# A change to a kernel

A Trainium2 kernel in raw Bass for eight cores. Each change is traced through the code before it is run; then its result is given, and at the end why.

## The inputs

From the reference program:

~~~python
kernel_name = 'mk_prb_d1_jaxref_1024_84a341'
def setup_inputs(seed: int = 0):
    np.random.seed(seed)
    _w = jnp.asarray
    def _L0_attn_setup():
        import jax, jax.numpy as jnp
        import numpy as np
        SCALE = 1024 ** (-0.5)
        key = jax.random.key(seed)
        ks = jax.random.split(key, 5)
        b, s, d = (4, 4096, 1024)
        x = jax.random.normal(ks[0], (b, s, d), dtype=jnp.float32)
        w_std = (2.0 / (d + d)) ** 0.5
        Wq = jax.random.normal(ks[1], (d, d), dtype=jnp.float32) * w_std
        Wk = jax.random.normal(ks[2], (d, d), dtype=jnp.float32) * w_std
        Wv = jax.random.normal(ks[3], (d, d), dtype=jnp.float32) * w_std
        Wr = jax.random.normal(ks[4], (d, d), dtype=jnp.float32) * w_std
        return {'x': x, 'Wq': Wq, 'Wk': Wk, 'Wv': Wv, 'Wr': Wr}
    _L0_attn_in = _L0_attn_setup()
    def _L0_ffn_setup():
        import jax, jax.numpy as jnp
        import numpy as np
        HIDDEN = 1024
        INNER = 4096
        def _weight_quant(w):
            scale = 1.0 / jnp.clip(jnp.mean(jnp.abs(w)), 1e-05)
            wq = jnp.clip(jnp.round(w * scale), -1.0, 1.0) / scale
            return w + jax.lax.stop_gradient(wq - w)
        def _act_quant(x):
            scale = 127.0 / jnp.clip(jnp.max(jnp.abs(x), axis=-1, keepdims=True), 1e-05)
            xq = jnp.clip(jnp.round(x * scale), -128.0, 127.0) / scale
            return x + jax.lax.stop_gradient(xq - x)
        def _bitlinear(x, w):
            return jnp.einsum('bsi,oi->bso', _act_quant(x), _weight_quant(w))
        key = jax.random.key(seed)
        k0, k1, k2, k3 = jax.random.split(key, 4)
        x = jax.random.normal(k0, (4, 2048, HIDDEN), dtype=jnp.float32)
        w_gate = jax.random.normal(k1, (INNER, HIDDEN), dtype=jnp.float32) / np.sqrt(HIDDEN)
        w_up = jax.random.normal(k2, (INNER, HIDDEN), dtype=jnp.float32) / np.sqrt(HIDDEN)
        w_down = jax.random.normal(k3, (HIDDEN, INNER), dtype=jnp.float32) / np.sqrt(INNER)
        return {'x': x, 'w_gate': w_gate, 'w_up': w_up, 'w_down': w_down}
    _L0_ffn_in = _L0_ffn_setup()
    _d = {
        "L0_attn_x": _L0_attn_in["x"],
        "L0_attn_Wq": _L0_attn_in["Wq"],
        "L0_attn_Wk": _L0_attn_in["Wk"],
        "L0_attn_Wv": _L0_attn_in["Wv"],
        "L0_attn_Wr": _L0_attn_in["Wr"],
        "L0_ffn_w_gate": _L0_ffn_in["w_gate"],
        "L0_ffn_w_up": _L0_ffn_in["w_up"],
        "L0_ffn_w_down": _L0_ffn_in["w_down"],
    }
    _x0 = _d["L0_attn_x"]
    _d["L0_attn_x"] = jax.random.normal(jax.random.fold_in(jax.random.key(seed), 1), (16, 2048, 1024), dtype=_x0.dtype)
    del _x0
    return _d
~~~

## The kernel

This version passes the check below. Parts that the changes do not touch are left out, as marked.

~~~python
import numpy as np
import concourse.bass as bass
import concourse.mybir as mybir
from concourse.bass_utils import run_bass_kernel_spmd
from contextlib import ExitStack
F32 = mybir.dt.float32
BF16 = mybir.dt.bfloat16
FP16 = mybir.dt.float16
FP8 = mybir.dt.float8e4
I32 = mybir.dt.int32
I16 = mybir.dt.int16
AF = mybir.ActivationFunctionType
# ... lines 13 to 15 left out
S = 2048
D = 1024
I = 4096
TP = 128
NTB = S // TP
NT = B * NTB
NP = NT // 2
ND = 4
FPAIR = ND // 2
SCALE = float(D) ** -0.5
# ... lines 26 to 31 stand in the diff
bn mv ln rstd xn16 tn xnT
# ... lines 33 to 46 stand in the diff
    x_h = nc.dram_tensor("x", [NT * TP, D], F32, kind="ExternalInput").ap()
    wq_h = nc.dram_tensor("wq", [D, D], F32, kind="ExternalInput").ap()
    wk_h = nc.dram_tensor("wk", [D, D], F32, kind="ExternalInput").ap()
    wvT_h = nc.dram_tensor("wvT", [D, D], F32, kind="ExternalInput").ap()
    wr_h = nc.dram_tensor("wr", [D, D], F32, kind="ExternalInput").ap()
    wgT_h = nc.dram_tensor("wgT", [D, I], F32, kind="ExternalInput").ap()
    wuT_h = nc.dram_tensor("wuT", [D, I], F32, kind="ExternalInput").ap()
    wdT_h = nc.dram_tensor("wdT", [I, D], F32, kind="ExternalInput").ap()
    y_h = nc.dram_tensor("y", [NT * TP, D], F32, kind="ExternalOutput").ap()
    hq_h = nc.dram_tensor("hq_s", [NT * TP, I], FP16, kind="Internal").ap()
    wd_s = nc.dram_tensor("wd_s", [128, 7 * 16 * 512], FP8, kind="Internal").ap()
    def sb(name, shape, dtype, off_kb):
        return nc.alloc_sbuf_tensor_at(name, shape, dtype, offset=int(off_kb * KB)).ap()
    def cut(ap, n, size):
        return [ap[:, i * size:(i + 1) * size] for i in range(n)]
# ... lines 62 to 74 left out
    cgu = sb("cgu", [128, 2 * NT], F32, 4.71875)
# ... lines 76 to 79 left out
    pneg, psum_, prec, xmax, xinv, xsc = [column(n, 5 + i) for i, n in enumerate(
        ("pneg", "psum_", "prec", "xmax", "xinv", "xsc"))]
# ... lines 82 to 84 left out
    wu8 = sb("wu8", [128, 8 * I], FP8, 40.25)
    gB11, gB21, gB22, gB12 = cut(wg8, 4, 8192)
    wq_sb = sb("wq_sb", [128, 8 * D], BF16, 40.25)
    xn16 = cut(sb("xn16", [128, 2 * D], BF16, 56.25), 2, D)
# ... lines 89 to 94 stand in the diff
    wring = cut(sb("wring", [128, 8 * D], F32, 152.25), 8, D)
    wring += cut(sb("wring2", [128, 3 * D], F32, 60.25), 3, D)
    xring = cut(sb("xring", [128, 4 * D], F32, 184.25), 4, D)
# ... lines 98 to 100 left out
    w2 = cut(sb("w2", [128, 2 * D], BF16, 210.25), 2, D)
    h_sb = cut(sb("h_sb", [128, 2 * I], F32, 136.25), 2, I)
    hq = cut(sb("hq", [128, 4 * D], FP16, 168.25), 4, D)
    g_sb = cut(sb("g_sb", [128, 4 * 512], F32, 176.25), 4, 512)
    ge = sb("ge", [128, 512], F32, 200.25)
    xi = cut(sb("xi", [128, 2 * D], FP16, 202.25), 2, D)
    xset = [sb("xset0", [128, 4 * D], FP16, 214.25), sb("xset1", [128, 4 * D], FP16, 206.25)]
# ... lines 108 to 117 left out
    xnr = cut(sb("xnr", [128, 2 * D], BF16, 202.25), 2, D)
    xt = cut(sb("xt", [128, 4 * D], BF16, 206.25), 4, D)
    P01 = nc.alloc_psum_tensor("P01", [128, D], F32).ap()
    P23 = nc.alloc_psum_tensor("P23", [128, D], F32).ap()
    P45 = nc.alloc_psum_tensor("P45", [128, D], F32).ap()
# ... lines 123 to 129 left out
    def half(ap, i):
        return ap[:, i * 512:(i + 1) * 512]
    def blk(ap, k):
        return ap[:, k * 128:(k + 1) * 128]
    def col(ap, t):
        return ap[:, t:t + 1]
    def on_slot(n, t):
        return 16 * (t // n + 1)
    def in_blocks(ap, n):
        return ap.rearrange("p (k r) -> p k r", k=n)
    bank11, bank12, bank21 = half(P01, 0), half(P01, 1), half(P23, 0)
    bankE, bankB = half(P45, 0), P6f
    side = [half(P23, 1), half(P45, 1), P7f]
    def rounded_through(t):
        if t < 2:
# ... lines 145 to 153 stand in the diff
        return (("rndg", "rndu")[n // 32], n % 32)
    def piece_order():
        out = [("wq", k) for k in range(8)]
# ... lines 157 to 169 left out
    PIECES = piece_order()
    POS = {p: i for i, p in enumerate(PIECES)}
# ... lines 172 to 180 left out
    def piece_src(p):
        kind, k = p
        if kind == "wq":
            return wq_h[(k % 8) * 128:(k % 8 + 1) * 128, :]
        if kind == "wk":
            return wk_h[(k % 8) * 128:(k % 8 + 1) * 128, :]
        w = wgT_h if kind in ("absg", "rndg") else wuT_h
        return w[(k % 8) * 128:(k % 8 + 1) * 128, (k // 8) * D:(k // 8 + 1) * D]
    def piece_freed(p):
        kind, k = p
        return {"wq": ("cv_wq", k + 1), "wk": ("cv_wk", k + 1),
# ... lines 192 to 202 stand in the diff
    JOINT += [("wq", k) for k in range(8)] + [("wr", 8 + k) for k in range(8)]
    JOINT += [("wq", 8 + k) for k in range(8)]
# ... lines 205 to 213 left out
    def joint_at(p):
        i = JPOS[p]
# ... lines 216 to 222 stand in the diff
    HI = {key: i + 1 for i, key in enumerate(chunks)}
    NUP = len(chunks) - 8 * ND
# ... lines 225 to 231 stand in the diff
    QI = {key: i for i, key in enumerate(pieces)}
    def stored(t):
# ... lines 234 to 256 left out
    with ExitStack() as stack:
        M = {n: stack.enter_context(nc.semaphore(n)) for n in EVENTS}
        block = stack.enter_context(nc.Block())
        def sync_prog(e):
            pos = [0]
            def pieces_through(p):
                while pos[0] <= POS[p]:
                    i = pos[0]
                    if BEFORE[i] >= 0:
                        name, value = piece_freed(PIECES[BEFORE[i]])
                        e.wait_ge(M[name], value)
                    e.dma_start(out=wring[SLOT[i]], in_=piece_src(PIECES[i])).then_inc(
                        M["w_ld%d" % SLOT[i]], 16)
                    pos[0] += 1
            def x_again(t):
                if t >= 4:
                    e.wait_ge(M["xv"], t - 3)
# ... lines 274 to 280 stand in the diff
                if t in (2, 3):
                    e.wait_ge(M["k_sum"], NT)
                elif 4 <= t < 8:
                    e.wait_ge(M["gu"], 16 * (p - 1))
                elif t >= 8:
                    e.wait_ge(M["up"], 16 * (p - 1 - FPAIR))
                out = xset[p % 2][:, (t % 2) * D:(t % 2 + 1) * D]
                e.dma_start_transpose(out=in_blocks(out, 8), in_=xi[t % 2]).then_inc(
                    M["xiT%d" % (t % 2)], 16)
            def down_piece(j):
                if j >= 4:
                    name, value = dpiece_freed(j - 4)
                    e.wait_ge(M[name], value)
                elif j == 0:
                    e.wait_ge(M["k"], 24)
                e.dma_start(out=dring[j % 4], in_=dpiece(j)).then_inc(M["d_ld%d" % (j % 4)], 16)
            def hq_store(t, c):
                n = QI[(t, c)]
                e.wait_ge(M["hq"], n + 1)
                e.dma_start(out=halves(hq_h[rows(t), :], c), in_=in_blocks(hq[n % 4], 2)).then_inc(
                    M["hq_st%d" % (n % 4)], 16)
# ... lines 302 to 309 left out
            def hidden_load(t):
                p, i = divmod(t, 2)
                for name, value in stored(t):
# ... lines 313 to 319 stand in the diff
                    e.wait_ge(M["dP3"], p - 1)
                e.dma_start_transpose(out=in_blocks(hrow[p % 2][i], 32), in_=hq_h[rows(t), :]).then_inc(
                    M["hqT%d" % (2 * (p % 2) + i)], 16)
            def x_rest(t):
                if t >= 4:
                    e.wait_ge(M["y_st%d" % (t % 4)], on_slot(4, t - 4))
# ... lines 326 to 332 stand in the diff
                    e.wait_ge(M["mix"], 2 * (t - 3))
                elif t == 0:
# ... lines 335 to 340 stand in the diff
            pieces_through(rounded(rounded_through(27) - 1))
# ... lines 342 to 356 stand in the diff
                for t in (2 * p + 4, 2 * p + 5):
                    if t < NT:
                        x_again(t)
                for c in range(4):
# ... lines 361 to 363 left out
                    for t, cc in quantised_beside(p, c):
                        hq_store(t, cc)
                    if 32 + n + 4 < 64:
                        down_piece(32 + n + 4)
# ... lines 368 to 378 left out
            e.wait_ge(M["up"], NUP)
# ... lines 380 to 397 left out
        def gpsimd_prog(e):
            e.iota(iotat[:], [[1, 128]], channel_multiplier=-1,
                   allow_small_or_imprecise_dtypes=True).then_inc(M["iota"], 1)
            for n in range(16):
                b, k = divmod(n, 8)
                slot, sem, value = piece_at(("wk", n))
                e.wait_ge(M[sem], value)
                e.wait_ge(M["gq"], b + 1)
                if b:
# ... lines 407 to 412 stand in the diff
                e.tensor_tensor(t1, b12, b11, ALU.subtract,
                                saturate=False).then_inc(M["dT"], 1)
                e.tensor_tensor(t3, b22, b12, ALU.subtract,
                                saturate=False).then_inc(M["dT"], 1)
                e.wait_ge(M["dT"], 4 * k + 1)
                e.tensor_tensor(t2, b22, t1, ALU.subtract,
                                saturate=False).then_inc(M["dT"], 1)
                e.wait_ge(M["dT"], 4 * k + 3)
                e.tensor_tensor(nt4, b21, t2, ALU.subtract,
                                saturate=False).then_inc(M["dT"], 1)
        def vector_prog(e):
# ... lines 424 to 428 left out
            def moments(t):
                xb = xring[t % 4]
                e.wait_ge(M["x_ld%d" % (t % 4)], on_slot(4, t))
                for i in range(2):
                    e.bn_stats(bnst[t % 2][:, 6 * i:6 * i + 6], half(xb, i)).then_inc(M["bn"], 1)
                e.wait_ge(M["bn"], 2 * t + 2)
                e.bn_aggr(mv[:, 2 * t:2 * t + 2], bnst[t % 2]).then_inc(M["mv"], 1)
            def normalise(t):
# ... lines 437 to 439 left out
                e.tensor_scalar(xn16[t % 2], xring[t % 4], col(mv, 2 * t), col(rstd, t),
                                ALU.subtract, ALU.mult).then_inc(M["xn16"], 1)
# ... lines 442 to 461 left out
            def key_weighted(t):
# ... lines 463 to 465 left out
                if t >= 2:
                    e.wait_ge(M["k_sum"], t - 1)
                else:
                    e.wait_ge(M["q_sum"], NT)
                e.scalar_tensor_tensor(w2[t % 2], pair[t % 2][:], col(prec, t), e_sb[:],
                                       ALU.mult, ALU.mult).then_inc(M["p_w2"], 1)
# ... lines 472 to 481 left out
            def ternary(n):
                kind, k = rounded(n)
                slot, _, _ = piece_at((kind, k))
                kk, cq = k % 8, k // 8
                if kind == "rndg":
                    b = ((0, 3), (1, 2))[kk // 4][cq // 2]
                    c = b * 8192 + (kk % 4) * 2048 + (cq % 2) * D
                    home = wg8[:, c:c + D]
                else:
                    home = wu8[:, kk * I + cq * D:kk * I + (cq + 1) * D]
                    if k == 0:
                        e.wait_ge(M["cv_wk"], 16)
                e.wait_ge(M["t_round"], n + 1)
                e.tensor_scalar(home, slot.bitcast(I32), 1.0, -1.0, ALU.min, ALU.max,
                                saturate=False).then_inc(M["tern"], 1)
            def key_total(b):
                e.wait_ge(M["gk_mm"], b + 1)
                e.tensor_scalar_mul(gkcol[:, 8 * b:8 * b + 8], P6f[:, 0:8],
# ... lines 500 to 506 stand in the diff
                e.wait_ge(M["xn"], t + 1)
                e.reduce_max(col(xmax, t), xring[t % 4], axis=AX.X,
                             apply_absolute_value=True).then_inc(M["xm"], 1)
            def rows_scale(t):
                e.wait_ge(M["xm"], t + 1)
                e.tensor_scalar(col(xinv, t), col(xmax, t), 1e-5, 1.0 / 127.0, ALU.max,
                                ALU.mult).then_inc(M["xinv"], 1)
                e.wait_ge(M["xinv"], t + 1)
                e.reciprocal(col(xsc, t), col(xinv, t)).then_inc(M["xs"], 1)
                e.tensor_scalar_mul(cgu[:, 2 * t:2 * t + 2], wmean[:, 0:2],
                                    col(xinv, t)).then_inc(M["cgu"], 1)
            def rows_whole(t):
                e.wait_ge(M["xv"], t + 1)
                e.tensor_copy(xi[t % 2], xi[t % 2].bitcast(I16)).then_inc(M["xi"], 1)
            def row_sums(p):
                a11, a12, a21, a22, s1, s2, s3, s4 = [xpart(p, i) for i in range(8)]
                n = 4 * (p - FPAIR)
                for i in range(2):
                    e.wait_ge(M["xiT%d" % i], on_slot(2, 2 * p + i))
                e.tensor_tensor(s1, a21, a22, ALU.add).then_inc(M["xS"], 1)
                e.tensor_tensor(s3, a11, a21, ALU.subtract).then_inc(M["xS"], 1)
                e.wait_ge(M["xS"], n + 1)
# ... lines 529 to 556 stand in the diff
            for k in range(4):
                query_in(k)
            normalise(1)
# ... lines 560 to 573 left out
            def ternaries(count):
                for n in range(done[0], count):
                    ternary(n)
                done[0] = max(done[0], count)
            for t in range(NT):
# ... lines 579 to 583 left out
                ternaries(rounded_through(t - 1))
                key_weighted(t)
                ternaries(rounded_through(t) - 1)
                if t == 10:
# ... lines 588 to 601 stand in the diff
                if t >= ND:
                    e.wait_ge(M["up"], n - 8 * ND)
                if t >= 2:
                    e.wait_ge(M["hv"], QI[(t - 2, jj % 4)] + 1)
                e.scalar_tensor_tensor(h_sb[t % 2][:, jj * 512:(jj + 1) * 512], bank,
                                       col(cgu, 2 * t + 1), g, ALU.mult,
                                       ALU.mult).then_inc(M["h"], 1)
            def hidden_max(t, c):
                e.wait_ge(M["h"], max(HI[(t, c)], HI[(t, c + 4)]))
                i = 4 * (t % 2) + c
                e.tensor_reduce(hm8[:, i:i + 1], halves(h_sb[t % 2], c), axis=AX.XY, op=ALU.max,
# ... lines 613 to 619 stand in the diff
                                ALU.mult).then_inc(M["hinv"], 1)
                e.wait_ge(M["hinv"], t + 1)
                e.reciprocal(col(hsc, t), col(hinv, t)).then_inc(M["hs"], 1)
            def hidden_whole(t, c):
# ... lines 624 to 637 stand in the diff
                        rows_max(t + 2)
# ... lines 639 to 646 stand in the diff
                    row_sums(FPAIR)
                    weight_sum(2)
                    weight_mean(2)
                hidden_scale(t)
            def down_cap(i):
# ... lines 652 to 657 left out
                e.tensor_scalar(out, in_blocks(dring[i % 4].bitcast(I32), 2), 1.0, -1.0, ALU.min,
                                ALU.max, saturate=False).then_inc(M["dcap"], 1)
            def gate_sum(p, c, event, bank, product, slot):
                n = 4 * (p - FPAIR) + c + 1
                e.wait_ge(M["gE"], n)
                e.wait_ge(M[product], n)
                e.tensor_tensor(g_sb[slot], bank, ge[:], ALU.add).then_inc(M[event], 1)
            for p in range(FPAIR, NP):
                t0, t1 = 2 * p, 2 * p + 1
# ... lines 667 to 707 left out
            def hidden_sums(p):
                a11, a12, a21, a22, s1, s2 = [hpart(p, i) for i in range(6)]
                for i in range(2):
                    e.wait_ge(M["hqT%d" % (2 * (p % 2) + i)], on_slot(2, p))
                if p == 0:
                    e.wait_ge(M["h"], len(chunks))
                e.tensor_tensor(s1, a21, a22, ALU.add).then_inc(M["dS"], 1)
                e.wait_ge(M["dS"], 3 * p + 1)
                e.tensor_tensor(a21, a11, a21, ALU.subtract).then_inc(M["dS"], 1)
                e.tensor_tensor(s2, s1, a11, ALU.subtract).then_inc(M["dS"], 1)
            def hidden_sum4(p):
                e.wait_ge(M["dP1"], p + 1)
                e.wait_ge(M["dS"], 3 * p + 3)
# ... lines 721 to 727 stand in the diff
                    e.wait_ge(M["xiT%d" % t], on_slot(2, NT - 2 + t))
                e.tensor_scalar(xnr[t % 2], xring[t % 4], col(mv, 2 * t), col(rstd, t),
                                ALU.subtract, ALU.mult).then_inc(M["xnr"], 1)
                e.tensor_scalar_mul(col(cdv, t), col(hinv, t), wmean[:, 2:3]).then_inc(M["cd"], 1)
            def add_part(key, bank, event, p):
# ... lines 733 to 735 left out
                e.wait_ge(M["xnr"], t + 1)
# ... lines 737 to 741 left out
            def add_mix(t, i):
                n = 2 * t + i
                e.wait_ge(M["mix"], n + 1)
# ... lines 745 to 799 left out
        def scalar_prog(e):
# ... lines 801 to 822 left out
            def key_exp(t):
                e.wait_ge(M["p_max"], t + 1)
                if t >= 1:
                    e.wait_ge(M["p_w2"], t)
# ... lines 827 to 830 left out
            def query_total(b):
                e.wait_ge(M["q_sum"], NTB * (b + 1))
# ... lines 833 to 835 left out
            def key_row(b):
                e.wait_ge(M["k_sum"], NTB * (b + 1))
                e.copy(key_home[b][0:1, :], P45[0:1, :]).then_inc(M["gk_row"], 1)
            def sum_abs(kind, n):
                name = ("wabs_g", "wabs_u", "wabs_d")[kind]
                if kind < 2:
                    slot, sem, value = piece_at((("absg", "absu")[kind], n))
                else:
                    slot, sem, value = dring[n % 4], "d_ld%d" % (n % 4), 16 * (n // 4 + 1)
                e.wait_ge(M[sem], value)
                if last_abs[0]:
                    e.wait_ge(M[last_abs[0][0]], last_abs[0][1])
                e.activation(junk[:], slot, AF.Abs,
                             accum_out=col(wsum, 32 * kind + n)).then_inc(M[name], 1)
                last_abs[0] = (name, n + 1)
            def round_piece(n):
                slot, sem, value = piece_at(rounded(n))
                e.wait_ge(M["ws_inv"], n // 32 + 1)
                e.wait_ge(M[sem], value)
                e.activation(slot.bitcast(I32), slot, AF.Copy,
                             scale=col(winv, n // 32)).then_inc(M["t_round"], 1)
            def rows_up(t):
                e.wait_ge(M["xs"], t + 1)
                if t >= 2:
                    e.wait_ge(M["xiT%d" % (t % 2)], on_slot(2, t - 2))
                elif t == 0:
                    e.wait_ge(M["cv_wk"], 16)
                e.activation(xi[t % 2].bitcast(I16), xring[t % 4], AF.Copy,
                             scale=col(xsc, t)).then_inc(M["xv"], 1)
# ... lines 865 to 876 left out
            for t in range(NT):
# ... lines 878 to 886 left out
                sum_abs(0, t)
                if 3 <= t < 31 and t % 2 == 1:
                    sum_abs(1, (t - 3) // 2)
            for t in range(NT):
# ... lines 891 to 895 left out
                if t < 9:
                    sum_abs(1, 14 + 2 * t)
# ... lines 898 to 905 stand in the diff
                e.activation(g, source, AF.Silu, scale=scale).then_inc(M["g"], 1)
            def gate_direct(t, jj):
                n = HI[(t, jj)]
                e.wait_ge(M["gu"], n)
                if n > 2:
                    e.wait_ge(M["h"], n - 2)
                silu(t, jj, half(P01, jj % 2), g_sb[jj % 2], col(cgu, 2 * t))
            def hidden_up(t, c):
                n = QI[(t, c)]
                e.wait_ge(M["hs"], t + 1)
                if n >= 4:
                    e.wait_ge(M["hq_st%d" % (n % 4)], 16 * (n // 4))
                e.activation(in_blocks(hq[n % 4].bitcast(I16), 2), halves(h_sb[t % 2], c), AF.Copy,
                             scale=col(hsc, t)).then_inc(M["hv"], 1)
            def down_round(i):
                j = 32 + i
                e.wait_ge(M["ws_inv"], 3)
                e.wait_ge(M["d_ld%d" % (j % 4)], 16 * (j // 4 + 1))
# ... lines 924 to 937 stand in the diff
                e.wait_ge(M[product], n + 1)
                e.copy(out, bank).then_inc(M[event], 1)
            for p in range(FPAIR, NP):
                t0, t1 = 2 * p, 2 * p + 1
                for c in range(4):
# ... lines 943 to 945 left out
                    if n == 0:
                        e.wait_ge(M["wabs_d"], 32)
                        e.wait_ge(M["h"], 8 * ND)
                    moved("gP1", n, bank11, bankB, "gBA")
                    if n:
                        e.wait_ge(M["g21"], n)
# ... lines 952 to 954 left out
                    e.wait_ge(M["gP2"], n + 1)
# ... lines 956 to 961 left out
                    e.wait_ge(M["g22"], n + 1)
                    silu(*second, g_sb[1], g_sb[1], col(cgu, 2 * t1))
                    e.wait_ge(M["g21"], n + 1)
# ... lines 965 to 969 left out
                    e.wait_ge(M["gP3"], n + 1)
# ... lines 971 to 973 left out
            def joint_load(j):
                if j == 0:
                    e.wait_ge(M["up"], 16 * (NP - 1 - FPAIR))
# ... lines 977 to 985 left out
            def value_in(k):
                slot, sem, value = joint_at(("wv", k))
                e.wait_ge(M[sem], value)
                if k == 0:
                    e.wait_ge(M["up"], NUP)
# ... lines 991 to 1048 left out
        def tensor_prog(e):
            e.wait_ge(M["consts"], NCONST)
            def turned(bank, of, event):
                for k in range(8):
                    inst = e.transpose(blk(bank, k), blk(of, k), ident[:])
                inst.then_inc(M[event], 1)
# ... lines 1055 to 1059 left out
            def project(t, w, event):
                for k in range(8):
                    if event == "q" and t == 0:
                        e.wait_ge(M["cv_wq"], k + 1)
                    for i in range(2):
                        c = k * D + i * 512
                        inst = e.matmul(half(pair[t % 2], i), blk(xnT[t], k), w[:, c:c + 512],
                                        start=(k == 0), stop=(k == 7))
                inst.then_inc(M[event], 1)
# ... lines 1069 to 1073 left out
            def key(t):
                e.wait_ge(M["p_w2"] if t >= 2 else M["q_w2"], t - 1 if t >= 2 else NT - 1 + t)
                if t % NTB == 0:
                    e.wait_ge(M["cv_wk"], 8 * (t // NTB + 1))
                project(t, wk_sb[t // NTB], "k")
            def total(t, event):
                for i in range(2):
                    inst = e.matmul(half(P45, i), ones_b[:], half(w2[t % 2], i),
                                    start=(t % NTB == 0), stop=(t % NTB == NTB - 1))
                inst.then_inc(M[event], 1)
# ... lines 1084 to 1088 left out
            def key_sum(t):
                e.wait_ge(M["p_w2"], t + 1)
# ... lines 1091 to 1099 left out
            def key_column(b):
                e.wait_ge(M["gk_row"], b + 1)
                for k in range(8):
                    inst = e.matmul(P6f[:, k:k + 1], blk(key_home[b], k)[0:1, :], ones_f[0:1, 0:1],
                                    start=True, stop=True)
                inst.then_inc(M["gk_mm"], 1)
# ... lines 1106 to 1113 left out
            for t in range(NT):
# ... lines 1115 to 1121 left out
                if t == 18:
                    key_column(0)
            key_sum(NT - 1)
            def gate_up(t, jj):
                n = 8 * t + jj
# ... lines 1127 to 1137 stand in the diff
                    c = (k % 4) * 2048 + (jj % 4) * 512
                    e.matmul(half(P01, jj % 2), blk(rows_of, k), g[:, c:c + 512],
                             start=(k == 0), stop=(k == 7))
                    c = k * I + jj * 512
# ... lines 1142 to 1152 stand in the diff
                    inst = e.matmul(bank, blk(xpart(p, part), k),
                                    w[:, k * 2048 + c * 512:k * 2048 + (c + 1) * 512],
                                    start=(k == 0 and not seeded), stop=(k == 3),
                                    skip_group_check=True)
                inst.then_inc(M[event], 1)
            def up(t, jj, n):
                if n >= 3:
                    e.wait_ge(M["h"], 8 * ND + n - 2)
                elif n == 0:
                    e.wait_ge(M["h"], 8 * ND)
                elif n == 1:
# ... lines 1164 to 1167 left out
                for k in range(8):
                    inst = e.matmul(side[n % 3], blk(rows_of, k),
                                    wu8[:, k * I + jj * 512:k * I + (jj + 1) * 512],
                                    start=(k == 0), stop=(k == 7))
                inst.then_inc(M["up"], 1)
            for p in range(FPAIR, NP):
                for c in range(4):
                    n = 4 * (p - FPAIR) + c
                    first, second, third, fourth = quad(p, c)
                    if c == 0:
                        for i in range(2):
                            e.wait_ge(M["xiT%d" % i], on_slot(2, 2 * p + i))
                    if n:
                        e.wait_ge(M["g22"], n)
# ... lines 1182 to 1188 stand in the diff
                    if c == 0:
                        e.wait_ge(M["xS"], 4 * (p - FPAIR + 1))
                    gate_part(p, c, "gP7", 6, gT3, bankE, False)
                    up(*first, 4 * n)
                    e.wait_ge(M["gBA"], n + 1)
                    gate_part(p, c, "gP6", 5, gT2, bankB, True)
                    gate_part(p, c, "gP2", 1, gB21, bank11, True)
                    up(*second, 4 * n + 1)
                    e.wait_ge(M["gBC"], n + 1)
                    gate_part(p, c, "gP5", 4, gT1, bankB, True)
                    gate_part(p, c, "gP4", 3, gnT4, bank21, True)
                    up(*third, 4 * n + 2)
                    e.wait_ge(M["gBD"], n + 1)
                    gate_part(p, c, "gP3", 7, gB22, bank12, True)
                    up(*fourth, 4 * n + 3)
            def down_part(p, event, part, b, bank, seeded):
                if p == 0:
                    e.wait_ge(M["wd_ld%d" % b], 16)
                for k in range(16):
                    inst = e.matmul(bank, blk(hpart(p, part), k), half(wdb[b], k),
                                    start=(k == 0 and not seeded), stop=(k == 15),
                                    skip_group_check=True)
                inst.then_inc(M[event], 1)
            def joint(b):
                e.wait_ge(M["cv_wv"], 8)
                e.wait_ge(M["cv_wr"], 8 * (b + 1))
                for m in range(8):
                    for i in range(2):
# ... lines 1217 to 1220 left out
                        else:
                            e.wait_ge(M["h"], len(chunks))
                        for k in range(8):
                            c = k * D + i * 512
                            inst = e.matmul(side[i],
                                            wvT_sb[:, k * D + m * 128:k * D + (m + 1) * 128],
                                            wr_sb[:, c:c + 512], start=(k == 0), stop=(k == 7))
                        inst.then_inc(M["wp%d" % b], 1)
            def mix(t, i):
                n = 2 * t + i
                b = t // NTB
                if i == 0:
                    e.wait_ge(M["xt_ld%d" % (t % 4)], on_slot(4, t))
# ... lines 1234 to 1240 left out
                for k in range(8):
                    c = k * D + i * 512
                    inst = e.matmul(side[n % 3], blk(xt[t % 4], k), wc_sb[b][:, c:c + 512],
                                    start=(k == 0), stop=(k == 7))
                inst.then_inc(M["mix"], 1)
            for p in range(NP):
# ... lines 1247 to 1250 left out
                e.wait_ge(M["hqT%d" % s], on_slot(2, p))
                if p:
                    e.wait_ge(M["ya"], YA[("P", 2 * p - 1, 1)])
                else:
                    e.wait_ge(M["g22"], 4 * (NP - FPAIR))
                down_part(p, "dP1", 0, 0, bankB, False)
                e.wait_ge(M["dS"], 3 * p + 2)
                if not p:
                    e.wait_ge(M["gE"], 4 * (NP - FPAIR))
# ... lines 1260 to 1270 left out
                e.wait_ge(M["hqT%d" % (s + 1)], on_slot(2, p))
# ... lines 1272 to 1314 left out
~~~

## The check

Each version is built for the chip and then run in the instruction-level simulator with its race detector on. The run must end, and the outputs must be finite and agree with the reference within bounds. A version can fail by a data race, a semaphore race, a deadlock, NaN or inf, wrong values, a read of memory that it has not written, or a refusal by the build. The simulator fills memory that was never written with NaN and refuses most reads of bytes that still belong to an earlier tile. The race detector takes semaphore waits and drains, with what follows from them, as order. Queue order serves between TensorE's matmuls and transposes, except in the row-tile case below; on another engine it does not order a compute instruction's write after an earlier compute instruction's read, whatever the distance. It also counts as data races, when nothing orders them, two engines on one PSUM bank and 32-partition quadrant, reads included; two matmuls from different row tiles of one tiling mode into one bank and quadrant; and two Pool instructions in which different Q7 cores both read or both write the same 16 partitions, the cores being counted from each operand's start partition. A wait on an engine's compute instruction covers its earlier compute instructions. Most reads of SBUF or PSUM bytes last written under another tensor's name are refused, padding included.

## Change 1, to the kernel above

~~~diff
--- before.py
+++ after.py
@@ -26,6 +26,7 @@
 EPS = 1e-5
 KB = 1024
 NCONST = 4
+KR = 44
 EVENTS = """iota consts
 x_ld0 x_ld1 x_ld2 x_ld3
 w_ld0 w_ld1 w_ld2 w_ld3 w_ld4 w_ld5 w_ld6 w_ld7 w_ld8 w_ld9 w_ld10
@@ -33,14 +34,14 @@
 q q_max q_exp q_rec q_w2 q_sum gq
 k p_max p_exp p_rec p_w2 k_sum gk_row gk_mm gk_col
 cv_wq cv_wk wabs_g wabs_u wabs_d ws_red ws_mm ws_mean ws_inv
-t_round tern gT
-xq_ld0 xq_ld1 xq_ld2 xq_ld3 xn xm xinv xs cgu xv xi xiT0 xiT1 xS
-gu gP1 gP2 gP3 gP4 gP5 gP6 gP7 up gBA gBC gBD gE g22 g21 g h
+u_ld0 u_ld1 u_ld2 u_ld3 u_ld4 u_ld5 u_ld6 u_ld7 t_round tern gT
+xn xm xinv xs cgu xv xi xiT0 xiT1 xS
+ga gu gP1 gP2 gP3 gP4 gP5 gP6 gP7 up gBA gBC gBD gE g22 g21 g h
 hm hx hinv hs hv hq hq_st0 hq_st1 hq_st2 hq_st3
 d_ld0 d_ld1 d_ld2 d_ld3 d_round dcap dT wd_st0 wd_st1
 wd_ld0 wd_ld1 wd_ld2 wd_ld3 wd_ld4 wd_ld5 wd_ld6
 hqT0 hqT1 hqT2 hqT3 dS dS4 cd dP1 dP2 dP3 dP4 dP5 dP6 dP7 dBA dBC dBD ya
-xr_ld0 xr_ld1 xr_ld2 xr_ld3 xnr xt_ld0 xt_ld1 xt_ld2 xt_ld3 mix y_st0 y_st1 y_st2 y_st3
+xnr xt_ld0 xt_ld1 xt_ld2 xt_ld3 mix y_st0 y_st1 y_st2 y_st3
 j_ld0 j_ld1 j_ld2 j_ld3 cv_wv cv_wr wp0 wp1 wc0 wc1""".split()
 def build_nc():
     nc = bass.Bass("TRN2", target_bir_lowering=False, dynamic_dma_scratch_size=2048)
@@ -89,6 +90,8 @@
     xnT = cut(sb("xnT", [128, NT * D], BF16, 72.25), NT, D)
     gT1, gT3, gT2, gnT4 = cut(sb("gT", [128, 4 * 8192], FP8, 72.25), 4, 8192)
     dring = cut(sb("dring", [128, 4 * D], F32, 104.25), 4, D)
+    uring = cut(sb("uring", [128, 4 * D], F32, 88.25), 4, D)
+    uring += cut(sb("uring2", [128, 4 * D], F32, 120.25), 4, D)
     stage = cut(sb("stage", [128, 2 * 4096], FP8, 120.25), 2, 4096)
     wk_sb = [sb("wk0_sb", [128, 8 * D], BF16, 136.25), sb("wk1_sb", [128, 8 * D], BF16, 72.25)]
     key_home = [sb("gk0", [128, D], F32, 136.25), sb("gk1", [128, D], F32, 148.25)]
@@ -145,9 +148,7 @@
             return 0
         if t < 9:
             return t - 1
-        if t < 15:
-            return 7 + ((t - 8) * 10) // 6
-        return 17 + ((t - 14) * 47 + 16) // 17
+        return 7 + ((t - 8) * (KR - 7) + 22) // 23
     def rounds_of(t):
         return range(rounded_through(t - 1), rounded_through(t))
     def rounded(n):
@@ -192,11 +193,16 @@
                 "absg": ("wabs_g", k + 1), "absu": ("wabs_u", k + 1),
                 "rndg": ("tern", k + 1), "rndu": ("tern", 32 + k + 1)}[kind]
     def piece_at(p):
+        if p not in POS:
+            i = p[1] + 32 - KR
+            return uring[i % 8], "u_ld%d" % (i % 8), 16 * (i // 8 + 1)
         i = POS[p]
         return wring[SLOT[i]], "w_ld%d" % SLOT[i], 16 * USES[i]
     def dpiece(j):
         k = j if j < 32 else (j - 32) // 2 + 16 * (j % 2)
         return wdT_h[k * 128:(k + 1) * 128, :]
+    def down_sums(t, jj):
+        return 8 + 12 * (t - 2) + (3 * jj + 1) // 2
     def dpiece_freed(j):
         return ("wabs_d", j + 1) if j < 32 else ("dcap", j - 31)
     JOINT = [("wv", k) for k in range(8)] + [("wr", k) for k in range(8)]
@@ -216,7 +222,8 @@
         return jring[i % 4], "j_ld%d" % (i % 4), 16 * (i // 4 + 1)
     def quad(p, c):
         return [(2 * p, c), (2 * p + 1, c + 4), (2 * p + 1, c), (2 * p, c + 4)]
-    chunks = [(t, jj) for t in range(ND) for jj in range(8)]
+    chunks = [(t, jj) for jj in range(8) for t in range(2)]
+    chunks += [(t, jj) for t in range(2, ND) for jj in range(8)]
     for p in range(FPAIR, NP):
         for c in range(4):
             chunks += quad(p, c)
@@ -225,7 +232,7 @@
     def quantised_beside(p, c):
         first = 2 * p - 1 if p == FPAIR else 2 * p - 2
         return [(t, c) for t in range(first, 2 * p)]
-    pieces = [(t - 1, c) for t in range(1, ND) for c in range(4)]
+    pieces = [(t, c) for t in range(ND - 1) for c in range(4)]
     for p in range(FPAIR, NP + 1):
         for c in range(4):
             pieces += quantised_beside(p, c)
@@ -274,7 +281,7 @@
                 elif t == 0:
                     e.wait_ge(M["xn16"], NT)
                 e.dma_start(out=xring[t % 4], in_=x_h[rows(t), :]).then_inc(
-                    M["xq_ld%d" % (t % 4)], 16)
+                    M["x_ld%d" % (t % 4)], 16)
             def turn_xi(t):
                 p = t // 2
                 e.wait_ge(M["xi"], t + 1)
@@ -313,7 +320,7 @@
                     e.wait_ge(M[name], value)
                 if p == 0:
                     e.wait_ge(M["gu"], 8 * ND)
-                    e.wait_ge(M["gT"], 16)
+                    e.wait_ge(M["gT"], 32)
                 elif p == 1:
                     e.wait_ge(M["up"], NUP)
                 else:
@@ -326,7 +333,7 @@
                 elif t == 0:
                     e.wait_ge(M["xv"], NT)
                 e.dma_start(out=xring[t % 4], in_=x_h[rows(t), :]).then_inc(
-                    M["xr_ld%d" % (t % 4)], 16)
+                    M["x_ld%d" % (t % 4)], 16)
             def turn_xn(t):
                 e.wait_ge(M["xnr"], t + 1)
                 if t >= 4:
@@ -335,6 +342,13 @@
                     e.wait_ge(M["up"], NUP)
                 e.dma_start_transpose(out=in_blocks(xt[t % 4], 8), in_=xnr[t % 2]).then_inc(
                     M["xt_ld%d" % (t % 4)], 16)
+            def up_piece(i):
+                if i >= 8:
+                    e.wait_ge(M["tern"], KR + i - 7)
+                elif i in (0, 4):
+                    e.wait_ge(M["k"], (NTB, NT)[i // 4])
+                e.dma_start(out=uring[i % 8], in_=piece_src(("rndu", KR - 32 + i))).then_inc(
+                    M["u_ld%d" % (i % 8)], 16)
             pieces_through(("wk", 8))
             for t in range(4):
                 x_again(t)
@@ -342,15 +356,33 @@
             turn_xi(0)
             pieces_through(rounded(rounded_through(30) - 1))
             turn_xi(1)
-            pieces_through(rounded(63))
-            for j in range(4):
+            pieces_through(rounded(KR - 1))
+            for i in range(8):
+                up_piece(i)
+            x_again(4)
+            x_again(5)
+            for a in range(16):
+                if a + 8 < 64 - KR:
+                    up_piece(a + 8)
+                if a in (6, 12):
+                    turn_xi(2 + a // 12)
+            x_again(6)
+            x_again(7)
+            for i in range(16, 64 - KR - 8):
+                up_piece(i + 8)
+            for j in range(12):
                 down_piece(j)
-            for t in range(ND):
-                x_again(t + 4)
+            for t in (2, 3):
                 for jj in range(8):
-                    down_piece(8 * t + jj + 4)
-                    if t and 2 <= jj < 6:
-                        hq_store(t - 1, jj - 2)
+                    for j in range(down_sums(t, jj), down_sums(t, jj + 1)):
+                        if j + 4 < 36:
+                            down_piece(j + 4)
+                    if t == 2 and jj >= 2:
+                        hq_store(*pieces[jj - 2])
+                    if t == 3 and jj in (0, 1):
+                        hq_store(*pieces[6 + jj])
+                    if t == 3 and jj >= 2 and jj < 6:
+                        hq_store(*pieces[6 + jj])
                     if jj == 5:
                         turn_xi(t + 2)
             for p in range(FPAIR, NP):
@@ -407,6 +439,23 @@
                     e.wait_ge(M["k"], k + 1)
                 e.tensor_tensor(wk_sb[b][:, k * D:(k + 1) * D], slot, gqbc[:],
                                 ALU.mult).then_inc(M["cv_wk"], 1)
+            def gate_block(n, out, a, b):
+                c = slice(n * D, (n + 1) * D)
+                e.tensor_tensor(out[:, c], a[:, c], b[:, c], ALU.subtract,
+                                saturate=False).then_inc(M["gT"], 1)
+            e.wait_ge(M["k_sum"], NT)
+            e.wait_ge(M["tern"], 32)
+            for n in range(8):
+                gate_block(n, gT1, gB12, gB11)
+            for n in range(8):
+                gate_block(n, gT3, gB22, gB12)
+            e.wait_ge(M["tern"], 64)
+            e.wait_ge(M["gT"], 8)
+            for n in range(8):
+                gate_block(n, gT2, gB22, gT1)
+            for n in range(8):
+                e.wait_ge(M["gT"], 17 + n)
+                gate_block(n, gnT4, gB21, gT2)
             for k in range(16):
                 b11, t3, t2, b21, t1, nt4, b22, b12 = cut(stage[k % 2], 8, 512)
                 e.wait_ge(M["dcap"], 2 * k + 2)
@@ -500,7 +549,7 @@
                                     1.0 / SCALE).then_inc(M["gk_col"], 1)
                 e.wait_ge(M["gk_col"], b + 1)
             def rows_normal(t):
-                e.wait_ge(M["xq_ld%d" % (t % 4)], on_slot(4, t))
+                e.wait_ge(M["x_ld%d" % (t % 4)], on_slot(4, NT + t))
                 e.tensor_scalar(xring[t % 4], xring[t % 4], col(mv, 2 * t), col(rstd, t),
                                 ALU.subtract, ALU.mult).then_inc(M["xn"], 1)
             def rows_max(t):
@@ -529,28 +578,6 @@
                 e.tensor_tensor(s2, s1, a11, ALU.subtract).then_inc(M["xS"], 1)
                 e.wait_ge(M["xS"], n + 3)
                 e.tensor_tensor(s4, a12, s2, ALU.subtract).then_inc(M["xS"], 1)
-            def gate_block(n):
-                k, i = divmod(n, 4)
-                b11, b21, b22, b12, t1, t3, t2, nt4 = [
-                    w[:, k * 2048:(k + 1) * 2048]
-                    for w in (gB11, gB21, gB22, gB12, gT1, gT3, gT2, gnT4)]
-                if n == 0:
-                    e.wait_ge(M["k_sum"], NT)
-                    e.wait_ge(M["tern"], 32)
-                if i == 0:
-                    e.tensor_tensor(t1, b12, b11, ALU.subtract,
-                                    saturate=False).then_inc(M["gT"], 1)
-                elif i == 1:
-                    e.tensor_tensor(t3, b22, b12, ALU.subtract,
-                                    saturate=False).then_inc(M["gT"], 1)
-                elif i == 2:
-                    e.wait_ge(M["gT"], 4 * k + 1)
-                    e.tensor_tensor(t2, b22, t1, ALU.subtract,
-                                    saturate=False).then_inc(M["gT"], 1)
-                else:
-                    e.wait_ge(M["gT"], 4 * k + 3)
-                    e.tensor_tensor(nt4, b21, t2, ALU.subtract,
-                                    saturate=False).then_inc(M["gT"], 1)
             moments(0)
             normalise(0)
             moments(1)
@@ -588,14 +615,14 @@
                     weight_sum(1)
                 if t == 19:
                     key_total(0)
-                if t in (24, 27):
-                    rows_normal((t - 24) // 3)
-                if t in (25, 28):
-                    rows_max((t - 25) // 3)
-                    rows_scale((t - 25) // 3)
-                if t in (26, 29):
-                    rows_whole((t - 26) // 3)
-            ternaries(64)
+                if t in (20, 23):
+                    rows_normal((t - 20) // 3)
+                if t in (21, 24):
+                    rows_max((t - 21) // 3)
+                    rows_scale((t - 21) // 3)
+                if t in (22, 25):
+                    rows_whole((t - 22) // 3)
+            ternaries(KR)
             def hidden(t, jj, bank, g):
                 n = HI[(t, jj)]
                 e.wait_ge(M["g"], n)
@@ -613,7 +640,7 @@
                                 apply_absolute_value=True).then_inc(M["hm"], 1)
             def hidden_scale(t):
                 i = 4 * (t % 2)
-                e.wait_ge(M["hm"], 4 * (t + 1) if t < ND else 8 * (t // 2) + 8)
+                e.wait_ge(M["hm"], 12 if t == 2 else 8 * (t // 2) + 8)
                 e.reduce_max(col(hmax, t), hm8[:, i:i + 4], axis=AX.X).then_inc(M["hx"], 1)
                 e.wait_ge(M["hx"], t + 1)
                 e.tensor_scalar(col(hinv, t), col(hmax, t), 1e-5, 1.0 / 127.0, ALU.max,
@@ -624,14 +651,35 @@
                 n = QI[(t, c)]
                 e.wait_ge(M["hv"], n + 1)
                 e.tensor_copy(hq[n % 4], hq[n % 4].bitcast(I16)).then_inc(M["hq"], 1)
-            for t in range(ND):
+            for a in range(16):
+                if a < 64 - KR:
+                    ternary(KR + a)
+                if a == 1:
+                    key_total(1)
+                for t in (2, 3):
+                    if a == 6 * t - 11:
+                        rows_normal(t)
+                    if a == 6 * t - 10:
+                        rows_max(t)
+                        rows_scale(t)
+                    if a == 6 * t - 7:
+                        rows_whole(t)
+            for a in range(16):
+                jj, t = divmod(a, 2)
+                if a + 16 < 64 - KR:
+                    ternary(KR + a + 16)
+                hidden(t, jj, half(P23, t), h_sb[t][:, jj * 512:(jj + 1) * 512])
+                if jj >= 4:
+                    hidden_max(t, jj - 4)
+            hidden_scale(0)
+            hidden_scale(1)
+            for t in range(2, ND):
                 for jj in range(8):
-                    n = 8 * t + jj
                     hidden(t, jj, half(P23, jj % 2), g_sb[jj % 2])
-                    if n == 1:
-                        key_total(1)
-                    if t and 1 <= jj < 5:
-                        hidden_whole(t - 1, jj - 1)
+                    if t == 2 and jj:
+                        hidden_whole(*pieces[jj - 1])
+                    if t == 3 and jj < 5:
+                        hidden_whole(*pieces[7 + jj])
                     if jj == 1:
                         rows_normal(t + 2)
                     if jj == 2:
@@ -639,8 +687,6 @@
                         rows_scale(t + 2)
                     if jj == 5:
                         rows_whole(t + 2)
-                    if jj % 2 == 0:
-                        gate_block(4 * t + jj // 2)
                     if jj >= 4:
                         hidden_max(t, jj - 4)
                 if t == ND - 1:
@@ -721,7 +767,7 @@
                 e.tensor_tensor(hpart(p, 0), hpart(p, 1), hpart(p, 5),
                                 ALU.subtract).then_inc(M["dS4"], 1)
             def rows_again(t):
-                e.wait_ge(M["xr_ld%d" % (t % 4)], on_slot(4, t))
+                e.wait_ge(M["x_ld%d" % (t % 4)], on_slot(4, 2 * NT + t))
                 if t >= 2:
                     e.wait_ge(M["xt_ld%d" % ((t - 2) % 4)], on_slot(4, t - 2))
                 else:
@@ -898,8 +944,8 @@
                     sum_abs(1, 15 + 2 * t)
                 for n in rounds_of(t):
                     round_piece(n)
-                if t in (25, 28):
-                    rows_up((t - 25) // 3)
+                if t in (21, 24):
+                    rows_up((t - 21) // 3)
             key_row(1)
             def silu(t, jj, source, g, scale):
                 n = HI[(t, jj)]
@@ -924,14 +970,32 @@
                 e.activation(dring[j % 4].bitcast(I32), dring[j % 4], AF.Copy,
                              scale=col(winv, 2)).then_inc(M["d_round"], 1)
             e.wait_ge(M["cgu"], 2)
-            e.wait_ge(M["tern"], 64)
+            e.wait_ge(M["tern"], KR)
             e.preload_act_table_set("silu_and_others")
-            for t in range(ND):
+            for a in range(16):
+                jj, t = divmod(a, 2)
+                e.wait_ge(M["ga"], a + 1)
+                silu(t, jj, half(P01, t), h_sb[t][:, jj * 512:(jj + 1) * 512], col(cgu, 2 * t))
+                if a < 64 - KR:
+                    round_piece(KR + a)
+                if a in (4, 10):
+                    rows_up(2 + a // 10)
+            for a in range(16):
+                if a + 16 < 64 - KR:
+                    round_piece(KR + a + 16)
+                if a >= 8:
+                    sum_abs(2, a - 8)
+            for t in range(2, ND):
                 for jj in range(8):
+                    if t == 2 and jj < 4:
+                        hidden_up(0, jj)
                     gate_direct(t, jj)
-                    sum_abs(2, 8 * t + jj)
-                    if t and jj < 4:
-                        hidden_up(t - 1, jj)
+                    for j in range(down_sums(t, jj), down_sums(t, jj + 1)):
+                        sum_abs(2, j)
+                    if t == 2 and jj >= 4:
+                        hidden_up(1, jj - 4)
+                    if t == 3 and jj < 4:
+                        hidden_up(2, jj)
                     if jj == 4:
                         rows_up(t + 2)
             def moved(product, n, out, bank, event):
@@ -1127,11 +1191,8 @@
                 b = jj // 4
                 if jj == 0:
                     e.wait_ge(M["xiT%d" % (t % 2)], on_slot(2, t))
-                if t == 0 and jj % 2 == 0:
-                    e.wait_ge(M["tern"], 40 + 4 * jj)
-                if n >= 2:
-                    e.wait_ge(M["g"], n - 1)
-                    e.wait_ge(M["h"], n - 1)
+                e.wait_ge(M["g"], n - 1)
+                e.wait_ge(M["h"], n - 1)
                 rows_of = xset[(t // 2) % 2][:, (t % 2) * D:(t % 2 + 1) * D]
                 for k in range(8):
                     g = ((gB11, gB12), (gB21, gB22))[k // 4][b]
@@ -1142,11 +1203,34 @@
                     inst = e.matmul(half(P23, jj % 2), blk(rows_of, k), wu8[:, c:c + 512],
                                     start=(k == 0), stop=(k == 7))
                 inst.then_inc(M["gu"], 1)
-            for t in range(ND):
+            def alone(a, gate):
+                jj, t = divmod(a, 2)
+                if gate and jj == 0:
+                    e.wait_ge(M["xiT%d" % t], 16)
+                if t == 0 and jj % 2 == 0:
+                    e.wait_ge(M["tern"], 4 * jj + (8 if gate else 40))
+                if a >= 2:
+                    e.wait_ge(M["g" if gate else "h"], a - 1)
+                elif not gate:
+                    e.wait_ge(M["p_w2"], NT)
+                for k in range(8):
+                    if gate:
+                        w = ((gB11, gB12), (gB21, gB22))[k // 4][jj // 4]
+                        c = (k % 4) * 2048 + (jj % 4) * 512
+                    else:
+                        w, c = wu8, k * I + jj * 512
+                    inst = e.matmul(half(P01 if gate else P23, t), blk(xset[0], 8 * t + k),
+                                    w[:, c:c + 512], start=(k == 0), stop=(k == 7))
+                inst.then_inc(M["ga" if gate else "gu"], 1)
+            for a in range(16):
+                alone(a, True)
+                if a == 1:
+                    key_column(1)
+            for a in range(16):
+                alone(a, False)
+            for t in range(2, ND):
                 for jj in range(8):
                     gate_up(t, jj)
-                    if t == 0 and jj == 0:
-                        key_column(1)
             weight_total(2)
             def gate_part(p, c, event, part, w, bank, seeded):
                 for k in range(4):
@@ -1182,7 +1266,7 @@
                     else:
                         e.wait_ge(M["gk_col"], 2)
                         e.wait_ge(M["gk_row"], 2)
-                        e.wait_ge(M["gT"], 16)
+                        e.wait_ge(M["gT"], 32)
                     gate_part(p, c, "gP1", 0, gB11, bankB, False)
                     if n:
                         e.wait_ge(M["gE"], n)
~~~

### Trace

**Step 1. The hunks in order.**
- `KR = 44`; new semaphores `u_ld0..7` and `ga`; `xq_ld*` and `xr_ld*` fold into `x_ld*`.
- `uring` at 88.25 and `uring2` at 120.25 KiB, four 4 KiB slots each.
- `rounded_through` ends at KR; `piece_at` sends later pieces to `uring`; `down_sums` is new.
- `chunks` interleaves tiles 0 and 1; `pieces` is re-expressed.
- Sync: `up_piece`, a new load order, `gT` target 32.
- Pool: takes over `gate_block`, as 32 pieces of 1024 columns.
- Vector: `gate_block` removed; `rows_*` moved earlier; most of the last ternaries go into a loop of 16; a second loop of 16 runs the other four and `hidden` on `half(P23, t)` with `g` in `h_sb`.
- Scalar: a loop of 16 waits `ga` and writes silu into `h_sb`; `round_piece` and `sum_abs` are re-spread.
- Tensor: `alone` does 16 gate products into P01, then 16 up products into P23.

**Step 2. Rounding count.** `rounded_through(31)` is 7 + (23*37 + 22)//23 = 7 + 37 = 44, which equals KR. `rounded_through(8)` is 7 on the earlier branch, and t = 9 gives 7 + 59//23 = 9. The body of `piece_order` is left out. `if p not in POS` covers pieces 44 to 63 if that body follows `rounds_of`.

**Step 3. Does a `uring` load overwrite live bytes?** `xnT` has 2 KiB per tile from 72.25, so `uring` lies on tiles 8 to 15 and `uring2` on tiles 24 to 31. `up_piece(0)` waits `k >= 16` and `up_piece(4)` waits `k >= 32`. Slots 1 to 3 and 5 to 7 follow on the same issuing queue. For i = 8 the wait is `tern >= 45`, and piece 44 gives exactly the 45th increment. For i = 19 it is `tern >= 56`, and the slot's earlier piece is n = 55. The loads use `u_ld(i%8)` with 16*(i//8+1), one semaphore per slot. This is ordered.

**Step 4. Pool's difference blocks.** `gT1` and `gT3` lie on `wk_sb[1]`; `k_sum >= NT` puts every key product before them. `tern >= 32` covers all gate weights. `gT2` and `gnT4` lie on `uring[0..3]`, and `tern >= 64` closes those reads. `gT >= 8` covers the `gT1` blocks, and `17 + n` is the increment of block n of `gT2`. The total of 32 matches the new waits. Each core reads and writes its own partitions.

**Step 5. Does silu into `h_sb` hit old data?** `h_sb[0]` covers 136.25 to 152.25 and `h_sb[1]` covers 152.25 to 168.25, which is `wring[0..3]`. Scalar waits `tern >= KR` first, after the last wring piece is used. The rndu ternary with k = 0 waits `cv_wk >= 16`, and rounding n >= 32 waits `ws_inv` for the absolute sums. `key_home[1]` at 148.25 is columns 3072 on, first written at a = 12. That silu waits `ga >= 13`, and `key_column(1)` was issued after `alone(1, True)`, so TensorE's in-order completion covers its read.

**Step 6. The gate side of `alone`.** a = 0 waits `xiT0 >= 16` and `tern >= 8`; jj = 2 waits 16 and jj = 6 waits 32, matching eight pieces per 1024 columns. a = 2 reuses P01 half 0 and waits `g >= 1`; a = 15 waits `g >= 14`. The first writes follow `key_sum(NT - 1)`, which waits `p_w2 >= 32`, so the reads of the key pair are done. Scalar waits `ga >= a + 1` before reading. The gate side holds.

**Step 7. The up side: what makes Vector wait for P23?** Tensor runs `alone(a, False)` only after all 16 gates. It writes `half(P23, t)` and increments `gu`. Vector runs `hidden(t, jj, half(P23, t), h_sb[t][...])`. The body prints `n = HI[(t, jj)]` and `e.wait_ge(M["g"], n)`, then `if t >= ND` (up), `if t >= 2` (hv), then the `scalar_tensor_tensor` that reads `bank`. For t = 0 and 1 only the `g` wait is executed. Formerly `gate_direct` waited `gu >= n` before raising `g`, so `g` implied that both products were done. The new silu loop waits only `ga`, which is raised by the gate product alone.

**Step 8. Can another wait supply the order?** At a = 0 Vector also runs `ternary(60)`, which waits `t_round >= 61`. Scalar issues that `round_piece` after silu 15, with waits on `w`-type loads (`u_ld`), `ws_inv` and `ga >= 16`. `ga` at 16 means the gates are done, not `alone(0, False)`, which comes next on the queue and itself waits `tern >= 40`, already met. The next ternaries wait `t_round` up to 64. `hidden_max` waits `h`, Vector's own count, and `hidden_scale` waits `hm`. Neither Scalar's second loop nor the loads behind it wait on `gu`. So nothing orders the write of P23 before Vector's read, for any of the 16 chunks. Tensor's a >= 2 does wait `h >= a - 1`, which orders only the reuse of a half.

A bank conflict goes with it. The Trainium skill's PSUM page says a TensorE write and a VectorE read of one bank and quadrant at once raise `PSUM_COLLISION`, and the hardware does not arbitrate. `hidden(0, 0)` may read P23 half 0 while `alone(0, False)` writes it, or before, when the bank still holds key products, giving wrong finite values.

**Step 9. The remaining places.** Does the new order lock up? `turn_xi(2)` at sync a = 6 needs `xi >= 3`, given by `rows_whole(2)` at Vector a = 5, after `rows_up(2)` at Scalar a = 4. Up products with a >= 2 wait `h`, which the unguarded `hidden` raises freely. `down_sums` gives 8 to 20 for tile 2 and 20 to 32 for tile 3, following sums 0 to 7. `hm` reaches 8 before `hidden_scale(0)`, 12 for tile 2 and 16 for tile 3. `gate_up(2, 0)` waits `g >= 15` and `h >= 15`, matching chunk 14 on the same halves. `x_ld` targets add NT and 2*NT uses, eight per slot for each pass. No cycle shows.

The write of `stage` over `uring2` follows `tern >= 64` through `alone`, `gu` and `gate_direct` to `d_round`.

**Step 10. Weighing.** The one fault found is the missing order between `alone(a, False)` writing P23 and `hidden` reading it for tiles 0 and 1. It is present on every schedule, since no wait chain reaches `gu`. Wrong values would follow behind it, but the unordered access is what the race detector should meet first. The forecast is a data race on PSUM.

Verdict before the run: it fails with a data race (chance of passing: 3 in 100).

### Result

The version failed with a data race.

~~~text
PsumBankConflict: PSUM bank conflict (core 0): DVE READ(P23) and the earlier PE WRITE(P23) both use PSUM bank 2, partitions 0-31, and nothing orders them: the earlier instruction is PE instruction #1562 and engine DVE is only synchronized with PE instructions through #1554.
Prior Instruction I-10768 :  PE Matmult out=[dt.float32@P23_set:[[1024, 128], [1, 512]]] in=[dt.float8e4@wu8_73_set+28672:[[32768, 128], [1, 512]], dt.float16@xset0_98_set+896:[[4096, 128], [1, 128]]] start_tensor_calc=False stop_tensor_calc=True tile_size=(128, 128) tile_position=(0, 0)  update:S[gu]++1
Current Instruction I-2467 : DVE TensorScalarPtr out=[dt.float32@h_sb_93_set:[[8192, 128], [1, 512]]] in=[dt.float32@P23_set:[[1024, 128], [1, 512]], dt.float32@cgu_56_set+1:[[64, 128], [1, 1]], dt.float32@h_sb_93_set:[[8192, 128], [1, 512]]] op0=AluOpType.mult reverse0=False op1=AluOpType.mult reverse1=False apply_transpose=False is_tensor_scalar_addr=False is_scalar_tensor_tensor=True is_tensor_tensor_scan=False negate_second_output=False  update:S[h]++1
~~~

## Trying a fix

Step 7 found this fault. PE instruction #1562 is the last matmul of `alone(0, False)`: k = 7, `wu8+28672`, `xset0+896`. DVE knows PE only through #1554, eight matmuls earlier, the last of `alone(15, True)`, which `ga` reports. `hidden` needs `gu` before it reads P23.

~~~diff
--- before.py
+++ after.py
@@ -669,4 +669,5 @@
                 if a + 16 < 64 - KR:
                     ternary(KR + a + 16)
+                e.wait_ge(M["gu"], a + 1)
                 hidden(t, jj, half(P23, t), h_sb[t][:, jj * 512:(jj + 1) * 512])
                 if jj >= 4:
~~~

Chunk a reads P23 only after the up product that raises `gu` to a + 1. No cycle is seen: `alone(a, False)` needs `h >= a - 1`, from chunk a - 2, and `tern` at 40, 48, 56 and 64, while `ternary(63)` runs at a = 3, before the demand at a = 12. Tiles 2 and 3 still get `gu` through `gate_direct`. The remaining risk is a second fault in moved loads or left-out lines. Chance of passing: 85 in 100.

The patched version passed the check.

The pass confirms that the wait closes the reported conflict and that this check finds no second fault; the patched version was not run on a chip. It cures the fault. `a + 1` names exactly the up product that chunk `a` reads, and the wait stands after that round's `ternary`, so nothing of the change is given up. The printed lines show no other consumer of tiles 0 and 1 in need of the same wait.

## Why change 1 failed

Before the change, `gate_direct` waited `gu >= n` ahead of the silu that raises `g`, so `g` implied both products, and `hidden` needed no wait of its own on the up product. The rule is on the Trainium skill's PSUM page: a TensorE write and a VectorE read of one bank and quadrant at once raise `PSUM_COLLISION`, with no arbitration. A chip would be exposed to that and to reading the bank before its product is there.

The trace in hindsight. Steps 7 and 8 decided it, and the message bears both out.

One phrase of step 9 is overstated: the "unguarded `hidden` raises freely". `hidden` waits `g`, as step 7 says, so it was held by the silu, though not by the up product. With `gu` added there is still no cycle, since an up product from a = 2 on waits for the `h` of the chunk two before it and, for some a, for `tern`, whose last count Vector raises at a = 3.

Step 2 rested on the left-out `piece_order`. The wrong values of steps 8 and 10 were not observed: the check stopped at the conflict. The pass of the patched version settles, for the simulator, the doubts weighed in steps 3 to 6 and 9.

To carry over. When a fused step is split so that a consumer's semaphore is raised after only one of two products, check that a wait, the consumer's own or one in the chain that leads to it, still orders the consumer after the other product, for each tile range its branches cover.
